# A change to a kernel

A Trainium2 kernel in Tile for eight cores. Each change is traced through the code before it is run; then its result is given, and at the end why.

## The inputs

From the reference program:

~~~python
kernel_name = 'mk_prb_d1_jaxref_r8_73f4d4'
~~~

The reference program's inputs, by name, type and shape, before any split over the cores:

~~~text
L0_attn_hidden_states: bfloat16 [32, 256, 128]
L0_attn_ln1_g: bfloat16 [128]
L0_attn_ln1_b: bfloat16 [128]
L0_attn_ln2_g: bfloat16 [128]
L0_attn_ln2_b: bfloat16 [128]
L0_attn_q_U: bfloat16 [128, 16, 48]
L0_attn_q_V: bfloat16 [16, 48, 8]
L0_attn_q_b: bfloat16 [16, 8]
L0_attn_k_U: bfloat16 [128, 16, 48]
L0_attn_k_V: bfloat16 [16, 48, 8]
L0_attn_k_b: bfloat16 [16, 8]
L0_attn_v_U: bfloat16 [128, 16, 48]
L0_attn_v_V: bfloat16 [16, 48, 8]
L0_attn_v_b: bfloat16 [16, 8]
L0_attn_out_U: bfloat16 [128, 96]
L0_attn_out_V: bfloat16 [96, 128]
L0_attn_out_b: bfloat16 [128]
L0_attn_fc1_U: bfloat16 [128, 64]
L0_attn_fc1_V: bfloat16 [64, 512]
L0_attn_fc1_b: bfloat16 [512]
L0_attn_fc2_U: bfloat16 [512, 64]
L0_attn_fc2_V: bfloat16 [64, 128]
L0_attn_fc2_b: bfloat16 [128]
L0_ffn_Wr: bfloat16 [128, 9]
L0_ffn_Wg: bfloat16 [9, 128, 352]
L0_ffn_Wu: bfloat16 [9, 128, 352]
L0_ffn_Wd: bfloat16 [9, 352, 128]
~~~

## The kernel

This version passes the check below. Parts that the changes do not touch are left out, as marked.

~~~python
import numpy as np
import ml_dtypes
import concourse.bass as bass
import concourse.tile as tile
from concourse import mybir
from concourse.kernels.custom_comms.mesh import tile_mesh_allgather_device
BF = mybir.dt.bfloat16
F32 = mybir.dt.float32
F16 = mybir.dt.float16
I32 = mybir.dt.int32
U16 = mybir.dt.uint16
U32 = mybir.dt.uint32
AF = mybir.ActivationFunctionType
ALU = mybir.AluOpType
AX = mybir.AxisListType
N_CORES = 8
NB = 4
S = 256
D = 128
T = NB * S
NT = T // 128
H, DH, R = 16, 8, 48
E, I, CAP = 9, 352, 320
NSLOT = E * CAP
NCH = NSLOT // 16
NEG = -30000.0
SHIFT = -30.0
KEYS = list(range(8)) + list(range(8, 32, 4)) + list(range(32, 256, 16))
NK0, NK1 = sum(k < 128 for k in KEYS), len(KEYS)
EPS = 1e-5
def input_shard_spec():
    return {"L0_attn_hidden_states": (("core_a", "core_b", "hbm"), None, None)}
def _pack(parts):
    offs, cols, o = {}, [], 0
    for name, a in parts:
        a = np.asarray(a, np.float32).reshape(128, -1)
        offs[name] = (o, o + a.shape[1])
        o += a.shape[1]
        cols.append(a)
    return offs, np.concatenate(cols, 1)
def _constants():
    p = np.arange(128)
    maskT = np.where(p[:, None] > p[None, :], NEG, 0.0)
    keys = np.array(KEYS)
    sub0 = np.where(keys[None, :NK0] > p[:, None], NEG, 0.0)
    sub1 = np.where(keys[None, :] > 128 + p[:, None], NEG, 0.0)
# ... lines 47 to 58 stand in the diff
        ("iota16", np.tile(np.arange(16)[None], (128, 1))),
        ("mod16", (p[:, None] % 16 == p[None, :] % 16)),
    ])
    ff = _pack([
# ... lines 63 to 68 stand in the diff
    return bf, hf, ff
def bc(ap, axis, n):
    u = ap.unsqueeze(axis)
    shape = list(u.shape)
    shape[axis] = n
    return u.broadcast_to(shape)
def kernel(tc, ins, outs):
    nc = tc.nc
    g = {k.replace("L0_attn_", "").replace("L0_ffn_", ""): v[:] for k, v in ins.items()}
    (bo, bnp), (ho, hnp), (fo, fnp) = _constants()
    cb_d = nc.inline_tensor(bnp.astype(ml_dtypes.bfloat16), name="cst_bf")
    ch_d = nc.inline_tensor(hnp.astype(np.float16), name="cst_hf")
    cf_d = nc.inline_tensor(fnp.astype(np.float32), name="cst_ff")
    from contextlib import ExitStack
# ... lines 83 to 96 stand in the diff
            else:
                nc.scalar.activation(out, in_, AF.Copy)
        x = sb("x", [128, NT, D])
        xsrc = g["hidden_states"].rearrange("b (p t) d -> p b (t d)", t=2)
        xv = x[:].rearrange("p (b t) d -> p b (t d)", t=2)
        nc.sync.dma_start(out=xv[:, 0:2], in_=xsrc[:, 0:2])
        cb = sb("cb", [128, bnp.shape[1]])
        nc.scalar.dma_start(out=cb[:], in_=cb_d[:, :])
# ... lines 105 to 140 stand in the diff
            nc.sync.dma_start(out=wg[:, e0:e0 + 3, 0:352], in_=g["Wg"][e0:e0 + 3].rearrange("e h i -> h e i"))
            nc.sync.dma_start(out=wu[:, e0:e0 + 3, 0:352], in_=g["Wu"][e0:e0 + 3].rearrange("e h i -> h e i"))
            if e0 == 0:
                nc.sync.dma_start(out=wd01[:].rearrange("p e c h -> p e (c h)"), in_=g["Wd"][:, 0:256, :].rearrange("e (p c) h -> p e (c h)", c=2))
                nc.sync.dma_start(out=wd2[:], in_=g["Wd"][:, 256:352, :].rearrange("e p h -> p e h"))
        oU = sb("oU", [128, 96]); nc.sync.dma_start(out=oU[:], in_=g["out_U"][:, :])
        oV = sb("oV", [96, 128]); nc.sync.dma_start(out=oV[:], in_=g["out_V"][:, :])
        f1U = sb("f1U", [128, 64]); nc.sync.dma_start(out=f1U[:], in_=g["fc1_U"][:, :])
        f1V = sb("f1V", [64, 512]); nc.sync.dma_start(out=f1V[:], in_=g["fc1_V"][:, :])
        f2U = sb("f2U", [128, 4, 64]); nc.sync.dma_start(out=f2U[:], in_=g["fc2_U"].rearrange("(c p) r -> p c r", p=128))
        f2V = sb("f2V", [64, 128]); nc.sync.dma_start(out=f2V[:], in_=g["fc2_V"][:, :])
        rowv = sb("rowv", [1, 6, D])
        nc.sync.dma_start(out=rowv[:, 0], in_=g["out_b"].unsqueeze(0))
        nc.sync.dma_start(out=rowv[:, 1], in_=g["fc2_b"].unsqueeze(0))
        nc.sync.dma_start(out=rowv[:, 2:6].rearrange("p a b -> p (a b)"), in_=g["fc1_b"].unsqueeze(0))
        warm = sb("warm", [128, 2], F32)
        nc.vector.memset(warm[:], 1.0)
        nc.scalar.activation(warm[:], warm[:], AF.Sqrt)
        nc.vector.memset(wg[:, :, 352:384], 0.0)
        nc.vector.memset(wu[:, :, 352:384], 0.0)
        va = sb("va", [128, NT, H, DH + 1])
# ... lines 162 to 234 stand in the diff
        M = sb("M", [128, NT, E])
        nc.vector.tensor_tensor(M[:], mask[:, :, 0], mask[:, :, 1], ALU.add)
        pps = psml([128, NT, E])
        nc.tensor.matmul(pps[:], C["tri"], M[:], start=True, stop=False)
        for k in range(1, NT):
            nc.tensor.matmul(pps[:, k:NT], C["ones"], M[:, 0:NT - k], start=False, stop=(k == NT - 1))
        posC = sb("posC", [128, NT, E], F32)
        nc.vector.tensor_tensor(posC[:], pps[:], CF["eC"].rearrange("p (t e) -> p t e", e=E), ALU.add)
        prod = sb("prod", [128, NT, 2, E], F32)
        nc.vector.tensor_tensor(prod[:], mask[:], bc(posC[:], 2, 2), ALU.mult)
        slot = sb("slot", [128, NT, 2], F32)
        nc.vector.tensor_reduce(slot[:], prod[:], AX.X, ALU.add)
        nc.vector.tensor_scalar(slot[:], slot[:], float(NSLOT - 1), None, ALU.min)
        sl_i = sb("sl_i", [128, 3, NT * 2], I32)
# ... lines 249 to 257 stand in the diff
        nc.vector.tensor_tensor(ob[:], bc(CH["iota16"], 1, NT * 2), bc(ab[:, 1], 2, 16), ALU.is_equal)
        nc.vector.tensor_tensor(ob[:].rearrange("p (t k) b -> p t (k b)", k=2), ob[:].rearrange("p (t k) b -> p t (k b)", k=2), bc(CF["tokid"], 2, 32), ALU.mult)
        oa = sb("oa", [128, NT * 2, NCH], F16)
        for i in range(NT * 2):
            nc.vector.tensor_scalar(oa[:, i], CH["iota"], ab[:, 0, i:i + 1], None, ALU.is_equal)
        tps = psml([16, NCH])
        for i in range(NT * 2):
            nc.tensor.matmul(tps[:], ob[:, i], oa[:, i], start=(i == 0), stop=(i == NT * 2 - 1))
        tok16 = sb("tok16", [16, NCH], F16)
# ... lines 267 to 324 stand in the diff
        nc.vector.tensor_copy(kc[:, :, 8:14], kTb[:, :, 8:32:4])
# ... lines 326 to 332 stand in the diff
        bst2 = sb("bst2", [128, NT, 6], F32)
        mv2 = sb("mv2", [128, NT, 2], F32)
        nmT = sb("nmT", [128, NB, 2, 128])
        for b in range(NB):
            nps = psml([128, 2, 128], BF)
            for s in range(2):
                t = 2 * b + s
                nk = (NK0, NK1)[s]
                ps = psml([128, H, nk])
                nc.tensor.matmul(ps[:], qT[:, t * 128:(t + 1) * 128], kbd[:, b, :, 0:nk], start=True, stop=False)
                nc.tensor.matmul(ps[:], ident, bc(C["sub%d" % s], 1, H), start=False, stop=True)
# ... lines 344 to 372 stand in the diff
            pv = psml([128, 2, H, DH + 1])
            for s in range(2):
                for hd in range(H):
                    gq, j = divmod(hd, 4)
                    hf, gi = divmod(gq, 2)
                    if s == 0:
                        nc.tensor.matmul(pv[:, s, hd], pts["A", hf][:, gi, j], va[:, 2 * b, hd], start=True, stop=True)
                    else:
                        nc.tensor.matmul(pv[:, s, hd], pts["B", hf][:, gi, j], va[:, 2 * b, hd], start=True, stop=False)
                        nc.tensor.matmul(pv[:, s, hd], pts["C", hf][:, gi, j], va[:, 2 * b + 1, hd], start=False, stop=True)
            nc.vector.reciprocal(rec[:, 2 * b:2 * b + 2], pv[:, :, :, DH])
            ctx = wk.tile([128, 2, H, DH], BF, name="ctx")
            nc.vector.tensor_tensor(ctx[:], pv[:, :, :, 0:DH], bc(rec[:, 2 * b:2 * b + 2], 3, DH), ALU.mult)
            ps = psml([128, 2, 128], BF)
            for s in range(2):
                nc.tensor.transpose(ps[:, s], ctx[:, s].rearrange("p h e -> p (h e)"), ident)
            cT = ctxT[:, b * S:(b + 1) * S]
            nc.vector.tensor_scalar(cT, ps[:].rearrange("p a b -> p (a b)"), PC["v_b"], None, ALU.add)
            ps = psml([128, 2, 128])
            for s in range(2):
                nc.tensor.matmul(ps[:, s], cT[:, s:S:2], Wo[:], start=True, stop=False)
                nc.tensor.matmul(ps[:, s], C["ones"][0:1, :], rowv[:, 0], start=False, stop=True)
            nc.vector.tensor_tensor(h[:, 2 * b:2 * b + 2], ps[:], xn[:, 2 * b:2 * b + 2], ALU.add)
            for t in (2 * b, 2 * b + 1):
# ... lines 397 to 425 stand in the diff
            out = sb(name, [m, k])
            cp("s", out[:], ps[:])
            return out
        oUT = tr_small("oUT", oU[:], 128, 96)
        Wo = sb("Wo", [128, 128])
        ps = psml([128, 128])
        nc.tensor.matmul(ps[:], oUT[:], oV[:], start=True, stop=True)
        cp("s", Wo[:], ps[:])
        f1UT = tr_small("f1UT", f1U[:], 128, 64)
        W1 = sb("W1", [128, 512])
        ps = psml()
        nc.tensor.matmul(ps[:], f1UT[:], f1V[:], start=True, stop=True)
        cp("s", W1[:], ps[:])
        ps = psml([64, 4, 128], BF)
        for c in range(4):
            nc.tensor.transpose(ps[:, c], f2U[:, c], ident)
        f2UT = sb("f2UT", [64, 4, 128])
        cp("s", f2UT[:], ps[:])
        ps = psml([128, 4, 128])
        for c in range(4):
            nc.tensor.matmul(ps[:, c], f2UT[:, c], f2V[:], start=True, stop=True)
        W2 = sb("W2", [128, 4, 128])
        cp("s", W2[:], ps[:])
        v2 = sb("v2", [128, NT], F32)
        rs2 = sb("rs2", [128, NT], F32)
        x2 = sb("x2", [128, NT, D])
        x2T = sb("x2T", [128, T])
        hm = sb("hm", [128, NB, 4, S])
        acc = sb("acc", [128, NT, D], F32)
        res = sb("res", [128, NT, D])
        yc = sb("yc", [128, 2052])
        for c0, c1 in ((0, 42), (42, 84), (84, 129)):
            n = min(c1 * 16, 2052) - c0 * 16
            nc.gpsimd.indirect_copy(yc[:, c0 * 16:c0 * 16 + n], yT[:], cidx[:, c0:c1], i_know_this_is_slow=True)
        odst = outs[0].rearrange("(r b) (p t) d -> p r b (t d)", r=N_CORES, t=2)
        mhalf = sb("mhalf", [128, 2], F32)
        nc.gpsimd.memset(mhalf[:], -0.5)
        def mlp(b):
            tt = slice(2 * b, 2 * b + 2)
            nc.vector.tensor_scalar(v2[:, tt], mv2[:, tt, 1], EPS, None, ALU.add)
            nc.gpsimd.tensor_tensor(rs2[:, tt], v2[:, tt], mhalf[:], ALU.pow)
            nc.gpsimd.tensor_tensor(acc[:, tt], x[:, tt], h[:, tt], ALU.add)
            for t in (2 * b, 2 * b + 1):
                nc.vector.tensor_scalar(x2[:, t], h[:, t], mv2[:, t, 0:1], rs2[:, t:t + 1], ALU.subtract, ALU.mult)
            ps = psml([128, 2, 128], BF)
            for i in range(2):
                nc.tensor.transpose(ps[:, i], x2[:, 2 * b + i], ident)
            cols = slice(b * S, b * S + S)
            nc.vector.tensor_scalar(x2T[:, cols], ps[:].rearrange("p a b -> p (a b)"), PC["ln2_g"], PC["ln2_b"], ALU.mult, ALU.add)
            p = pbig()
            for c in range(4):
                po = p[:, c // 2, (c % 2) * 256:(c % 2) * 256 + 256]
                nc.tensor.matmul(po, W1[:, c * 128:(c + 1) * 128], x2T[:, cols], start=True, stop=False)
                nc.tensor.matmul(po, rowv[:, 2 + c], C["ones"][0:1, 0:1].broadcast_to([1, 256]), start=False, stop=True)
            nc.scalar.activation(hm[:, b].rearrange("p c s -> p (c s)"), p[:].rearrange("p a b -> p (a b)"), AF.Gelu_apprx_tanh)
            mp = psml([128, 2, 128])
            for s in range(2):
                for c in range(4):
                    nc.tensor.matmul(mp[:, s], hm[:, b, c, s * 128:(s + 1) * 128], W2[:, c], start=(c == 0), stop=False)
                nc.tensor.matmul(mp[:, s], C["ones"][0:1, :], rowv[:, 1], start=False, stop=True)
            yp = psml([128, 2, 2, 128])
            for k in range(2):
                for s in range(2):
                    o0 = b * 512 + k * 256 + s * 128
                    nc.tensor.matmul(yp[:, k, s], yc[:, o0:o0 + 128], ident, start=True, stop=True)
            for s in range(2):
                t = 2 * b + s
                nc.vector.scalar_tensor_tensor(acc[:, t], yp[:, 0, s], wgt[:, 0, t:t + 1], acc[:, t], ALU.mult, ALU.add)
                nc.vector.scalar_tensor_tensor(acc[:, t], yp[:, 1, s], wgt[:, 1, t:t + 1], acc[:, t], ALU.mult, ALU.add)
            nc.vector.tensor_tensor(res[:, tt], mp[:], acc[:, tt], ALU.add)
        def send(b0, n):
            w = n * 256
            every = sb("every%d" % b0, [128, N_CORES, w])
            tile_mesh_allgather_device(tc, every[:], res[:, 2 * b0:2 * b0 + 2 * n].rearrange("p t d -> p (t d)"), "R p f -> S p R f", replica_groups=[list(range(8))])
            for q in range(n):
                (nc.sync if q else nc.scalar).dma_start(out=odst[:, :, b0 + q], in_=every[:, :, q * 256:(q + 1) * 256])
        p1 = scores(1)
        attend(0, pend)
        p2 = scores(2)
        attend(1, p1)
# ... lines 506 to 515 left out
~~~

## The check

Each version is built for the chip and then run in the instruction-level simulator with its race detector on. The run must end, and the outputs must be finite and agree with the reference within bounds. A version can fail by a data race, a semaphore race, a deadlock, NaN or inf, wrong values, a read of memory that it has not written, or a refusal by the build. The simulator fills memory that was never written with NaN and refuses most reads of bytes that still belong to an earlier tile. Tile gives a tile its slot at its first write; tiles of one tag take their slots in the order in which the code first writes them, while other ready work may be reordered; a deadlock over slots is found when the kernel is built. The race detector takes semaphore waits and drains, with what follows from them, as order. Queue order serves between TensorE's matmuls and transposes, except in the row-tile case below; on another engine it does not order a compute instruction's write after an earlier compute instruction's read, whatever the distance. It also counts as data races, when nothing orders them, two engines on one PSUM bank and 32-partition quadrant, reads included; two matmuls from different row tiles of one tiling mode into one bank and quadrant; and two Pool instructions in which different Q7 cores both read or both write the same 16 partitions, the cores being counted from each operand's start partition. A wait on an engine's compute instruction covers its earlier compute instructions. Most reads of SBUF or PSUM bytes last written under another tensor's name are refused, padding included.

## Change 1, to the kernel above

~~~diff
--- before.py
+++ after.py
@@ -47,12 +47,10 @@
     sel = (p[:, None] % 32 == np.arange(4)[None])
     tri = (p[:, None] < p[None, :])
     headmask = (p[:, None] // DH == np.arange(H)[None])
-    rows = np.arange(6)[None, :] * 128 + p[:, None]
-    vmask = (rows[:, :, None] // R == np.arange(H)[None, None])
+    vmask = (p[:, None] // 48 == np.arange(2)[None])
     bf = _pack([
-        ("ident", np.eye(128)), ("vmask", vmask), ("ones", np.ones((128, 128))),
+        ("ident", np.eye(128)), ("ones", np.ones((128, 128))),
         ("maskT", maskT), ("sub0", sub0), ("sub1", sub1), ("sel", sel), ("headmask", headmask), ("tri", tri),
-        ("strip", ((p[:, None] % 32) // DH == np.arange(4)[None])),
     ])
     hf = _pack([
         ("iota", np.tile(np.arange(NCH)[None], (128, 1))),
@@ -63,6 +61,7 @@
         ("iota9", np.tile(np.arange(E)[None], (128, 1))),
         ("eC", np.tile(np.tile(np.arange(E) * CAP, NT)[None], (128, 1))),
         ("tokid", np.arange(NT)[None] * 128 + p[:, None]),
+        ("vmask", vmask),
         ("qh", (p[:, None] // 16 == np.arange(8)[None])),
         ("strip", ((p[:, None] % 32) // DH == np.arange(4)[None])),
     ])
@@ -83,14 +82,13 @@
     with ExitStack() as st:
         sp = st.enter_context(tc.sbuf_pool(name="sb", bufs=1))
         wk = st.enter_context(tc.sbuf_pool(name="wk", bufs=3))
-        big = st.enter_context(tc.psum_pool(name="big", bufs=2))
-        sml = st.enter_context(tc.psum_pool(name="sml", bufs=4))
         def sb(name, shape, dt=BF):
             return sp.tile(shape, dt, name=name)
+        pools = {}
         def pbig():
-            return big.tile([128, 2, 512], F32, name="pb")
+            return pools["big"].tile([128, 2, 512], F32, name="pb")
         def psml(shape=(128, 512), dt=F32):
-            return sml.tile(list(shape), dt, name="ps")
+            return pools["sml"].tile(list(shape), dt, name="ps")
         def cp(eng, out, in_):
             if eng == "v":
                 nc.vector.tensor_copy(out, in_)
@@ -105,36 +103,37 @@
         nc.sync.dma_start(out=xv[:, 2:4], in_=xsrc[:, 2:4])
         C = {k: cb[:, a:b] for k, (a, b) in bo.items()}
         Us, Vs = {}, {}
-        for n, e in (("k", nc.scalar), ("q", nc.sync), ("v", nc.sync)):
+        for n in "kqv":
             Us[n] = sb(n + "U", [128, H * R])
+            Vs[n] = sb(n + "V", [96, 8, DH])
+        def load_u(n, e):
             e.dma_start(out=Us[n][:], in_=g[n + "_U"].rearrange("d h r -> d (h r)"))
-        for n in "kqv":
-            Vs[n] = sb(n + "V", [128, 6, DH])
         def load_v(n, e):
-            e.dma_start(out=Vs[n][:], in_=g[n + "_V"].rearrange("h r e -> (h r) e").rearrange("(c p) e -> p c e", p=128))
-        wr = sb("wr", [128, E])
-        nc.gpsimd.dma_start(out=wr[:], in_=g["Wr"][:, :])
-        load_v("k", nc.gpsimd)
-        load_v("q", nc.gpsimd)
+            e.dma_start(out=Vs[n][:], in_=g[n + "_V"].rearrange("(c z) r e -> (z r) c e", z=2))
+        load_u("k", nc.sync)
+        load_v("k", nc.scalar)
+        load_u("q", nc.sync)
+        load_v("q", nc.scalar)
+        load_u("v", nc.sync)
         load_v("v", nc.sync)
+        wr = sb("wr", [128, E + 1])
+        nc.gpsimd.memset(wr[:, E:E + 1], 1.0)
+        nc.gpsimd.dma_start(out=wr[:, 0:E], in_=g["Wr"][:, :])
+        colv = sb("colv", [128, 12])
+        pcols = ["ln1_g", "ln1_b", "k_b", "q_b", "v_b", "ln2_g", "ln2_b"]
         cf = sb("cf", [128, fnp.shape[1]], F32)
-        nc.gpsimd.dma_start(out=cf[:], in_=cf_d[:, :])
         CF = {k: cf[:, a:b] for k, (a, b) in fo.items()}
+        for o, n in enumerate(pcols):
+            if o == 2:
+                nc.gpsimd.dma_start(out=cf[:], in_=cf_d[:, :])
+            src = g[n]
+            if len(src.shape) == 2:
+                src = src.rearrange("h e -> (h e)")
+            with nc.allow_non_contiguous_dma(reason="small per-partition vectors"):
+                nc.gpsimd.dma_start(out=colv[:, o:o + 1], in_=src.unsqueeze(1))
         ch = sb("ch", [128, hnp.shape[1]], F16)
         nc.sync.dma_start(out=ch[:], in_=ch_d[:, :])
         CH = {k: ch[:, a:b] for k, (a, b) in ho.items()}
-        colv = sb("colv", [128, 12])
-        pcols = [("ln1_g", 1), ("ln1_b", 1), ("k_b", 1), ("q_b", 1), ("v_b", 1), ("ln2_g", 1), ("ln2_b", 1)]
-        o = 0
-        pc = {}
-        for n, w in pcols:
-            src = g[n]
-            if len(src.shape) == 2:
-                src = src.rearrange("h e -> (h e)")
-            pc[n] = (o, o + w)
-            with nc.allow_non_contiguous_dma(reason="small per-partition vectors"):
-                nc.gpsimd.dma_start(out=colv[:, o:o + w], in_=src.rearrange("(c p) -> p c", p=128))
-            o += w
         wg = sb("wg", [128, E, 384]); wu = sb("wu", [128, E, 384])
         wd01 = sb("wd01", [128, E, 2, 128]); wd2 = sb("wd2", [96, E, 128])
         for e0 in (0, 3, 6):
@@ -162,73 +161,91 @@
         nc.vector.memset(va[:, :, :, DH:DH + 1], 1.0)
         negm = sb("negm", [128, NT, 4, 32])
         nc.vector.memset(negm[:], 0.0)
+        colf = sb("colf", [128, 12], F32)
+        PC = {n: colf[:, i:i + 1] for i, n in enumerate(pcols + ["q_bs"])}
+        ident = C["ident"]
+        start = ExitStack()
+        pools["sml"] = start.enter_context(tc.psum_pool(name="start", bufs=8))
+        def seq(ap, t0):
+            return ap[:, t0 * 128:(t0 + 4) * 128].rearrange("p (b s t) -> p b t s", b=2, t=2)
+        def transposed(src):
+            ps = psml([128, NT, 128], BF)
+            for t in range(NT):
+                nc.tensor.transpose(ps[:, t], src[:, t], ident)
+            return ps
+        xT = sb("xT", [128, T])
+        ps = transposed(x)
+        for t0 in (0, 4):
+            cp("s", xT[:, t0 * 128:(t0 + 4) * 128], ps[:, t0:t0 + 4].rearrange("p a b -> p (a b)"))
+        lps = psml([128, NT + 1, E + 1])
+        nc.tensor.matmul(lps[:, NT], C["ones"], wr[:], start=True, stop=True)
+        for t in range(NT):
+            nc.tensor.matmul(lps[:, t], xT[:, t * 128:(t + 1) * 128], wr[:], start=True, stop=True)
         bst = sb("bst", [128, NT, 6], F32)
         mv = sb("mv", [128, NT, 2], F32)
         vv = sb("vv", [128, 2, NT], F32)
         rr = sb("rr", [128, 2, NT], F32)
         xn = sb("xn", [128, NT, D])
         xs = sb("xs", [128, NT, D])
-        mean, var = mv[:, :, 0], mv[:, :, 1]
-        r0, r1 = rr[:, 0], rr[:, 1]
+        r0 = rr[:, 0]
         for t0 in (0, 4):
             tt = slice(t0, t0 + 4)
             for t in range(t0, t0 + 4):
                 nc.vector.bn_stats(bst[:, t], x[:, t])
+            for t in range(t0, t0 + 4):
                 nc.vector.bn_aggr(mv[:, t], bst[:, t])
             nc.vector.tensor_scalar(vv[:, 0, tt], mv[:, tt, 1], EPS, None, ALU.add)
             nc.vector.tensor_scalar(vv[:, 1, tt], mv[:, tt, 1], 1.0 + EPS, EPS * EPS, ALU.mult, ALU.add)
             nc.scalar.activation(vv[:, :, tt], vv[:, :, tt], AF.Sqrt)
+        xnT = sb("xnT", [128, T])
+        yT = sb("yT", [128, NSLOT])
+        nc.vector.tensor_copy(colf[:, 0:2], colv[:, 0:2])
+        UT, Vb, W = {}, {}, {}
+        for n in "kqv":
+            Vb[n] = sb(n + "Vb", [96, 8, 2, DH])
+            for z in range(2):
+                nc.gpsimd.tensor_scalar(Vb[n][:, :, z], Vs[n][:], CF["vmask"][0:96, z:z + 1], None, ALU.mult)
+            if n == "k":
+                nc.gpsimd.tensor_copy(colf[:, 2:7], colv[:, 2:7])
+                nc.gpsimd.tensor_scalar(colf[:, 7:8], colv[:, 3:4], 1.0 / np.sqrt(DH), None, ALU.mult)
+        def merge_weight(n):
+            ps = psml([96, 8, 128], BF)
+            for c in range(8):
+                nc.tensor.transpose(ps[:, c], Us[n][:, c * 96:(c + 1) * 96], ident)
+            UT[n] = sb(n + "UT", [96, 8, 128])
+            cp("s", UT[n][:], ps[:])
+            ps = psml([128, 8, 16])
+            for c in range(8):
+                nc.tensor.matmul(ps[:, c], UT[n][:, c], Vb[n][:, c].rearrange("p z e -> p (z e)"), start=True, stop=True)
+            W[n] = sb("W" + n, [128, 128])
+            nc.scalar.activation(W[n][:], ps[:].rearrange("p c e -> p (c e)"), AF.Copy, scale=1.0 / np.sqrt(DH) if n == "q" else 1.0)
+        merge_weight("k")
+        merge_weight("q")
+        for t0 in (0, 4):
+            tt = slice(t0, t0 + 4)
             nc.vector.reciprocal(rr[:, :, tt], vv[:, :, tt])
             for t in range(t0, t0 + 4):
                 nc.vector.tensor_scalar(xs[:, t], x[:, t], mv[:, t, 0:1], rr[:, 1, t:t + 1], ALU.subtract, ALU.mult)
-        colf = sb("colf", [128, 12], F32)
-        nc.gpsimd.tensor_copy(colf[:, 0:o], colv[:, 0:o])
-        nc.gpsimd.tensor_scalar(colf[:, o:o + 1], colf[:, pc["q_b"][0]:pc["q_b"][1]], 1.0 / np.sqrt(DH), None, ALU.mult)
-        pc["q_bs"] = (o, o + 1)
-        PC = {n: colf[:, a:b] for n, (a, b) in pc.items()}
-        xnT = sb("xnT", [128, T])
-        yT = sb("yT", [128, NSLOT])
-        ident = C["ident"]
-        def transpose_into(src_tiles, consume, n=4):
-            for t0 in range(0, len(src_tiles), n):
-                ps = psml([128, n, 128], BF)
-                for i in range(n):
-                    nc.tensor.transpose(ps[:, i], src_tiles[t0 + i], ident)
-                consume(t0, ps)
-        def seq(ap, t0):
-            return ap[:, t0 * 128:(t0 + 4) * 128].rearrange("p (b s t) -> p b t s", b=2, t=2)
-        def tiles(ps):
-            return ps[:].rearrange("p (b t) s -> p b t s", t=2)
-        xT = sb("xT", [128, T])
-        transpose_into([x[:, t] for t in range(NT)], lambda t0, ps: cp("s", xT[:, t0 * 128:(t0 + 4) * 128], ps[:].rearrange("p a b -> p (a b)")))
+        for t in range(NT):
+            nc.gpsimd.tensor_scalar(xn[:, t], x[:, t], mv[:, t, 0:1], rr[:, 0, t:t + 1], ALU.subtract, ALU.mult)
         x1T = sb("x1T", [128, T])
-        transpose_into([xs[:, t] for t in range(NT)], lambda t0, ps: nc.scalar.activation(
-            seq(x1T, t0), tiles(ps), AF.Identity, scale=PC["ln1_g"], bias=PC["ln1_b"]))
-        lps = psml([128, 81])
-        for t in range(NT):
-            nc.tensor.matmul(lps[:, t * 9:t * 9 + 9], xT[:, t * 128:(t + 1) * 128], wr[:], start=True, stop=True)
-        nc.tensor.matmul(lps[:, 72:81], C["ones"], wr[:], start=True, stop=True)
+        ps = transposed(xs)
+        for t0 in (0, 4):
+            nc.scalar.activation(seq(x1T, t0), ps[:, t0:t0 + 4].rearrange("p (b t) s -> p b t s", t=2), AF.Identity, scale=PC["ln1_g"], bias=PC["ln1_b"])
         csum = sb("csum", [128, E], F32)
-        nc.vector.tensor_copy(csum[:], lps[:, 72:81])
+        nc.vector.tensor_scalar(csum[:], lps[:, NT, 0:E], 1.0 / D, None, ALU.mult)
+        xsum = sb("xsum", [128, NT], F32)
+        nc.vector.tensor_copy(xsum[:], lps[:, 0:NT, E])
         mcs = sb("mcs", [128, NT, E], F32)
-        nc.vector.tensor_tensor(mcs[:], bc(mean, 2, E), bc(csum[:], 1, NT), ALU.mult)
+        nc.vector.tensor_tensor(mcs[:], bc(xsum[:], 2, E), bc(csum[:], 1, NT), ALU.mult)
         lg = sb("lg", [128, NT, E], F32)
-        nc.vector.tensor_tensor(lg[:], lps[:, 0:72].rearrange("p (t e) -> p t e", e=E), mcs[:], ALU.subtract)
+        nc.vector.tensor_tensor(lg[:], lps[:, 0:NT, 0:E], mcs[:], ALU.subtract)
         mx = sb("mx", [128, NT, 8], F32)
         mi = sb("mi", [128, NT, 8], U32)
         for t in range(NT):
             nc.vector.max(mx[:, t], lg[:, t])
+        for t in range(NT):
             nc.vector.max_index(mi[:, t], mx[:, t], lg[:, t])
-        dl = sb("dl", [128, NT], F32)
-        nc.vector.tensor_tensor(dl[:], mx[:, :, 1], mx[:, :, 0], ALU.subtract)
-        nc.vector.tensor_tensor(dl[:], dl[:], r0, ALU.mult)
-        ex = sb("ex", [128, NT], F32)
-        nc.scalar.activation(ex[:], dl[:], AF.Exp)
-        wgt = sb("wgt", [128, 2, NT], F32)
-        den = sb("den", [128, NT], F32)
-        nc.vector.tensor_scalar(den[:], ex[:], 1.0, None, ALU.add)
-        nc.vector.reciprocal(wgt[:, 0], den[:])
-        nc.vector.tensor_tensor(wgt[:, 1], ex[:], wgt[:, 0], ALU.mult)
         mask = sb("mask", [128, NT, 2, E], F32)
         for k in range(2):
             nc.vector.tensor_tensor(mask[:, :, k], bc(CF["iota9"], 1, NT), bc(mi[:, :, k], 2, E), ALU.is_equal)
@@ -249,9 +266,6 @@
         nc.vector.tensor_copy(sl_i[:, 0], slot[:].rearrange("p t k -> p (t k)"))
         nc.vector.tensor_scalar(sl_i[:, 1], sl_i[:, 0], 4, None, ALU.logical_shift_right)
         nc.vector.tensor_scalar(sl_i[:, 2], sl_i[:, 0], 15, None, ALU.bitwise_and)
-        for t in range(NT):
-            nc.vector.tensor_scalar(xn[:, t], x[:, t], mv[:, t, 0:1], rr[:, 0, t:t + 1], ALU.subtract, ALU.mult)
-        transpose_into([xn[:, t] for t in range(NT)], lambda t0, ps: cp("s", xnT[:, t0 * 128:(t0 + 4) * 128], ps[:].rearrange("p a b -> p (a b)")))
         ab = sb("ab", [128, 2, NT * 2], F32)
         nc.vector.tensor_copy(ab[:], sl_i[:, 1:3])
         ob = sb("ob", [128, NT * 2, 16], F16)
@@ -267,58 +281,25 @@
         nc.vector.tensor_copy(tok16[:], tps[:])
         tps = psml([128, NCH])
         nc.tensor.matmul(tps[:], CH["mod16"][0:16, :], tok16[:], start=True, stop=True)
+        ps = transposed(xn)
+        for t0 in (0, 4):
+            cp("s", xnT[:, t0 * 128:(t0 + 4) * 128], ps[:, t0:t0 + 4].rearrange("p a b -> p (a b)"))
         gidx = sb("gidx", [128, NCH], U16)
         nc.vector.tensor_copy(gidx[:], tps[:])
         xg = sb("xg", [128, NSLOT])
         GW = 3 * CAP
         for k in range(3):
             nc.gpsimd.indirect_copy(xg[:, k * GW:(k + 1) * GW], xnT[:], gidx[:, k * GW // 16:(k + 1) * GW // 16], i_know_this_is_slow=True)
-        srhs = sb("srhs", [128, 2, 2, NT, 8], F16)
-        for k in range(2):
-            for w in range(2):
-                nc.vector.scalar_tensor_tensor(
-                    srhs[:, w, k], bc(ab[:, w].rearrange("p (t k) -> p t k", k=2)[:, :, k], 2, 8),
-                    16.0 if w == 0 else 1.0, bc(CF["qh"], 1, NT), ALU.mult, ALU.mult)
-        sps = psml([128, 128])
-        for w in range(2):
-            nc.tensor.matmul(sps[:], CH["mod16"], srhs[:, w].rearrange("p k t q -> p (k t q)"), start=(w == 0), stop=(w == 1))
-        cidx = sb("cidx", [128, 129], U16)
-        nc.gpsimd.memset(cidx[:, 128:129], 0)
-        for k in range(2):
-            nc.vector.tensor_copy(cidx[:, 0:128].rearrange("p (b k c) -> p k b c", b=NB, k=2)[:, k], sps[:].rearrange("p (k b c) -> p k b c", k=2, b=NB)[:, k])
-        W = {}
-        for n in "qkv":
-            ut = sb(n + "UT", [128, 6, 128])
-            for c0, nn in ((0, 4), (4, 2)):
-                ps = psml([128, nn, 128], BF)
-                for i in range(nn):
-                    nc.tensor.transpose(ps[:, i], Us[n][:, (c0 + i) * 128:(c0 + i + 1) * 128], ident)
-                cp("s" if n != "k" else "v", ut[:, c0:c0 + nn], ps[:])
-            vbd = sb(n + "Vbd", [128, 6, H, DH])
-            vm = C["vmask"].rearrange("p (c h) -> p c h", c=6)
-            nc.gpsimd.tensor_tensor(vbd[:], bc(Vs[n][:], 2, H), bc(vm, 3, DH), ALU.mult)
-            ps = psml([128, 128])
-            for c in range(6):
-                nc.tensor.matmul(ps[:], ut[:, c], vbd[:, c].rearrange("p h e -> p (h e)"), start=(c == 0), stop=(c == 5))
-            W[n] = sb("W" + n, [128, 128])
-            cp("s", W[n][:], ps[:])
-        def proj(w):
-            p = pbig()
+        def proj(w, out, bias):
             for hh in range(2):
-                nc.tensor.matmul(p[:, hh], w[:], x1T[:, hh * 512:(hh + 1) * 512], start=True, stop=True)
-            return p[:].rearrange("p a b -> p (a b)")
+                cols = slice(hh * 512, hh * 512 + 512)
+                p = psml()
+                nc.tensor.matmul(p[:], w[:], x1T[:, cols], start=True, stop=True)
+                nc.scalar.activation(out[:, cols], p[:], AF.Identity, bias=bias)
         kT = sb("kT", [128, T])
-        nc.scalar.activation(kT[:], proj(W["k"]), AF.Identity, bias=PC["k_b"])
+        proj(W["k"], kT, PC["k_b"])
         qT = sb("qT", [128, T])
-        nc.scalar.activation(qT[:], proj(W["q"]), AF.Identity, scale=1.0 / np.sqrt(DH), bias=PC["q_bs"])
-        qj = sb("qj", [128, 4, T])
-        for j in range(4):
-            nc.vector.tensor_scalar(qj[:, j], qT[:], CF["strip"][:, j:j + 1], None, ALU.mult)
-        for t0 in (0, 4):
-            ps = psml([128, 4, H, DH])
-            for i in range(4):
-                nc.tensor.matmul(ps[:, i].rearrange("p h e -> p (h e)"), x1T[:, (t0 + i) * 128:(t0 + i + 1) * 128], W["v"][:], start=True, stop=True)
-            nc.scalar.activation(va[:, t0:t0 + 4, :, 0:DH], ps[:], AF.Copy)
+        proj(W["q"], qT, PC["q_bs"])
         kc = sb("kc", [128, NB, NK1])
         kTb = kT[:].rearrange("p (b s) -> p b s", b=NB)
         nc.vector.tensor_copy(kc[:, :, 0:8], kTb[:, :, 0:8])
@@ -326,7 +307,7 @@
         nc.vector.tensor_copy(kc[:, :, 14:28], kTb[:, :, 32:256:16])
         kbd = sb("kbd", [128, NB, H, NK1])
         for b in range(NB):
-            nc.gpsimd.tensor_tensor(kbd[:, b], bc(C["headmask"], 2, NK1), bc(kc[:, b], 1, H), ALU.mult)
+            (nc.vector if b == 0 else nc.gpsimd).tensor_tensor(kbd[:, b], bc(C["headmask"], 2, NK1), bc(kc[:, b], 1, H), ALU.mult)
         h = sb("h", [128, NT, D], F32)
         rec = sb("rec", [128, NT, H], F32)
         ctxT = sb("ctxT", [128, T])
@@ -344,29 +325,64 @@
                 nc.vector.tensor_reduce(negm[:, t, :, 0:4], ps[:].rearrange("p (g j) k -> p g j k", g=4), AX.X, ALU.max, negate=True)
                 nc.tensor.transpose(nps[:, s], negm[:, t].rearrange("p g j -> p (g j)"), ident)
             cp("v", nmT[:, b], nps[:])
+        qj = sb("qj", [128, 4, T])
+        for j in range(4):
+            nc.vector.tensor_scalar(qj[:, j], qT[:], CF["strip"][:, j:j + 1], None, ALU.mult)
+        merge_weight("v")
+        for t0 in (0, 4):
+            ps = psml([128, 4, H, DH])
+            for i in range(4):
+                nc.tensor.matmul(ps[:, i].rearrange("p h e -> p (h e)"), x1T[:, (t0 + i) * 128:(t0 + i + 1) * 128], W["v"][:], start=True, stop=True)
+            nc.scalar.activation(va[:, t0:t0 + 4, :, 0:DH], ps[:], AF.Copy)
+        dl = sb("dl", [128, NT], F32)
+        nc.vector.tensor_tensor(dl[:], mx[:, :, 1], mx[:, :, 0], ALU.subtract)
+        nc.vector.tensor_tensor(dl[:], dl[:], r0, ALU.mult)
+        ex = sb("ex", [128, NT], F32)
+        nc.scalar.activation(ex[:], dl[:], AF.Exp)
+        wgt = sb("wgt", [128, 2, NT], F32)
+        den = sb("den", [128, NT], F32)
+        nc.vector.tensor_scalar(den[:], ex[:], 1.0, None, ALU.add)
+        nc.vector.reciprocal(wgt[:, 0], den[:])
+        nc.vector.tensor_tensor(wgt[:, 1], ex[:], wgt[:, 0], ALU.mult)
+        srhs = sb("srhs", [128, 2, 2, NT, 8], F16)
+        for k in range(2):
+            for w in range(2):
+                nc.vector.scalar_tensor_tensor(
+                    srhs[:, w, k], bc(ab[:, w].rearrange("p (t k) -> p t k", k=2)[:, :, k], 2, 8),
+                    16.0 if w == 0 else 1.0, bc(CF["qh"], 1, NT), ALU.mult, ALU.mult)
+        sps = psml([128, 128])
+        for w in range(2):
+            nc.tensor.matmul(sps[:], CH["mod16"], srhs[:, w].rearrange("p k t q -> p (k t q)"), start=(w == 0), stop=(w == 1))
+        cidx = sb("cidx", [128, 129], U16)
+        nc.gpsimd.memset(cidx[:, 128:129], 0)
+        for k in range(2):
+            nc.vector.tensor_copy(cidx[:, 0:128].rearrange("p (b k c) -> p k b c", b=NB, k=2)[:, k], sps[:].rearrange("p (k b c) -> p k b c", k=2, b=NB)[:, k])
+        start.close()
+        pools["big"] = st.enter_context(tc.psum_pool(name="big", bufs=3))
+        pools["sml"] = st.enter_context(tc.psum_pool(name="sml", bufs=2))
         def scores(b):
             pts = {}
             for blk, (tb, sbk) in (("A", (0, 0)), ("B", (0, 1)), ("C", (1, 1))):
                 diag = tb == sbk
                 ks = b * S + tb * 128
                 qs = b * S + sbk * 128
+                p = [pbig(), pbig()]
+                if diag:
+                    for gq in range(4):
+                        nc.tensor.matmul(p[gq // 2][:, gq % 2], ident, bc(C["maskT"], 1, 4), start=True, stop=False)
+                for j in range(4):
+                    for gq in range(4):
+                        g32 = gq * 32
+                        nc.tensor.matmul(p[gq // 2][:, gq % 2, j * 128:(j + 1) * 128], kT[g32:g32 + 32, ks:ks + 128], qj[g32:g32 + 32, j, qs:qs + 128],
+                                         start=(not diag and j == 0), stop=False)
+                for j in range(4):
+                    for gq in range(4):
+                        g32 = gq * 32
+                        nc.tensor.matmul(p[gq // 2][:, gq % 2, j * 128:(j + 1) * 128], C["sel"][g32:g32 + 32, j:j + 1].broadcast_to([32, 128]), nmT[g32:g32 + 32, b, sbk],
+                                         start=False, stop=(j == 3))
                 for hf in range(2):
-                    p = pbig()
-                    if diag:
-                        for gi in range(2):
-                            nc.tensor.matmul(p[:, gi], ident, bc(C["maskT"], 1, 4), start=True, stop=False)
-                    for j in range(4):
-                        for gi in range(2):
-                            g32 = (2 * hf + gi) * 32
-                            nc.tensor.matmul(p[:, gi, j * 128:(j + 1) * 128], kT[g32:g32 + 32, ks:ks + 128], qj[g32:g32 + 32, j, qs:qs + 128],
-                                             start=(not diag and j == 0), stop=False)
-                    for j in range(4):
-                        for gi in range(2):
-                            g32 = (2 * hf + gi) * 32
-                            nc.tensor.matmul(p[:, gi, j * 128:(j + 1) * 128], C["sel"][g32:g32 + 32, j:j + 1].broadcast_to([32, 128]), nmT[g32:g32 + 32, b, sbk],
-                                             start=False, stop=(j == 3))
                     pt = wk.tile([128, 2, 4, 128], BF, name="pt%s%d" % (blk, hf), bufs=2)
-                    nc.scalar.activation(pt[:].rearrange("p a j s -> p (a j s)"), p[:].rearrange("p a s -> p (a s)"), AF.Exp, bias=SHIFT)
+                    nc.scalar.activation(pt[:].rearrange("p a j s -> p (a j s)"), p[hf][:].rearrange("p a s -> p (a s)"), AF.Exp, bias=SHIFT)
                     pts[blk, hf] = pt
             return pts
         def attend(b, pts):
@@ -397,29 +413,24 @@
                 nc.vector.bn_stats(bst2[:, t], h[:, t])
                 nc.vector.bn_aggr(mv2[:, t], bst2[:, t])
         pend = scores(0)
+        HC = CAP // 2
         for e in range(E):
-            rhs = xg[:, e * CAP:(e + 1) * CAP]
-            gp = pbig()
-            for c in range(2):
-                nc.tensor.matmul(gp[:, c, 0:CAP], wg[:, e, c:256:2], rhs, start=True, stop=True)
-            up = pbig()
-            for c in range(2):
-                nc.tensor.matmul(up[:, c, 0:CAP], wu[:, e, c:256:2], rhs, start=True, stop=True)
-            sg = wk.tile([128, 3, CAP], BF, name="sg")
-            hid = wk.tile([128, 3, CAP], BF, name="hid")
-            nc.scalar.activation(sg[:, 0:2], gp[:, :, 0:CAP], AF.Silu)
-            nc.vector.tensor_tensor(hid[:, 0:2], up[:, :, 0:CAP], sg[:, 0:2], ALU.mult)
-            g2 = psml()
-            nc.tensor.matmul(g2[:, 0:CAP], wg[:, e, 256:384], rhs, start=True, stop=True)
-            u2 = psml()
-            nc.tensor.matmul(u2[:, 0:CAP], wu[:, e, 256:384], rhs, start=True, stop=True)
-            nc.scalar.activation(sg[:, 2], g2[:, 0:CAP], AF.Silu)
-            nc.vector.tensor_tensor(hid[:, 2], u2[:, 0:CAP], sg[:, 2], ALU.mult)
+            gp, up = pbig(), pbig()
+            for w, p in ((wg, gp), (wu, up)):
+                for c in range(3):
+                    for hh in range(2):
+                        rhs = xg[:, e * CAP + hh * HC:e * CAP + (hh + 1) * HC]
+                        nc.tensor.matmul(p[:, hh, c * HC:(c + 1) * HC], w[:, e, 256:384] if c == 2 else w[:, e, c:256:2], rhs, start=True, stop=True)
+            sg = wk.tile([128, 2, 3 * HC], BF, name="sg")
+            hid = wk.tile([128, 2, 3 * HC], BF, name="hid")
+            nc.scalar.activation(sg[:], gp[:, :, 0:3 * HC], AF.Silu)
+            nc.vector.tensor_tensor(hid[:], up[:, :, 0:3 * HC], sg[:], ALU.mult)
             yp = psml()
-            nc.tensor.matmul(yp[:, 0:CAP], wd01[:, e, 0], hid[:, 0], start=True, stop=False)
-            nc.tensor.matmul(yp[:, 0:CAP], wd01[:, e, 1], hid[:, 1], start=False, stop=False)
-            nc.tensor.matmul(yp[:, 0:CAP], wd2[:, e], hid[0:96, 2], start=False, stop=True)
-            cp("s" if e % 2 else "v", yT[:, e * CAP:(e + 1) * CAP], yp[:, 0:CAP])
+            for hh in range(2):
+                for c in range(3):
+                    k, wd = (96, wd2[:, e]) if c == 2 else (128, wd01[:, e, c])
+                    nc.tensor.matmul(yp[:, hh * HC:(hh + 1) * HC], wd, hid[0:k, hh, c * HC:(c + 1) * HC], start=(c == 0), stop=(c == 2))
+            cp("s", yT[:, e * CAP:(e + 1) * CAP], yp[:, 0:CAP])
         def tr_small(name, src, k, m):
             ps = psml([m, k], BF)
             nc.tensor.transpose(ps[:], src, ident)
~~~

### Trace

1. The hunks, in diff order.
   - Constants: `vmask` becomes [128,2] and moves from the bf16 pack to the f32 pack; bf16 `strip` is dropped.
   - PSUM pools: `big` (2 slots) and `sml` (4) at the top give way to a `pools` dict.
   - Loads: U, V, `wr` (now 10 columns), `colv` and `cf` are reordered over queues; V becomes [96,8,8].
   - Front end: pool `start` with 8 slots, `transposed`, `lps` [128,9,10], split layer-norm loops, `merge_weight`, `xn` on Pool, `xsum` in place of `mean`.
   - Router weights, `srhs`/`cidx`, `qj` and `va` move later; `proj` uses two one-bank tiles; `kbd` for b=0 goes to the vector engine.
   - `start.close()`, then `big` with 3 slots and `sml` with 2.
   - `scores`: both halves at once, four row groups interleaved.
   - FFN: each expert is split into two 160-token halves.

2. Names. `C["vmask"]` and `C["strip"]` are gone. The old `vbd` block was the only printed reader of the first, and it is removed; `qj` reads `CF["strip"]`, which stays. `mean`, `var`, `r1`, `pc` and the old column counter were read only in replaced lines. `r0` is kept and read by `dl`. `Wo`, `W1` and `rowv` are untouched. No dangling name is printed.

3. V layout. `"(c z) r e -> (z r) c e"` with z=2 puts head 2c+z, rank r at partition 48z+r: 96 partitions, and z stride 384 = 48 times r stride 8, so z and r merge. `Us[n][:, c*96:(c+1)*96]` holds columns h*48+r for heads 2c and 2c+1, so its transpose has the same partition order. `Vb[:, c, z']` keeps only rows with p//48 == z'. The matmul for c=0 gives columns 0..15 as head 0 then head 1; c=7 gives heads 14 and 15. Flattened, the column is head*8+e, the old order. Each c is one K=96 matmul, so nothing needs accumulating across c.

4. Scaling. `W["q"]` takes 1/sqrt(8) in its evacuation, and `qT` is `Identity` with bias `PC["q_bs"]`. Its index in `pcols + ["q_bs"]` is 7, written by `colf[:, 7:8]` from `colv[:, 3:4]`, which is `q_b`. Is the scale applied twice? `proj` passes no scale, so once. Columns 0:2 are written by the vector engine and 2:7 by Pool, all earlier in the code than any reader; 8..11 are never read.

5. Router. `wr[:, 9]` is set to 1.0 and `wr[:, 0:9]` comes by DMA: disjoint bytes, ten columns all written before the matmuls. `lps[:, 8]` is the column sums; `lps[:, t, 9]` is the sum of x over D. `csum` is divided by 128, so `mcs` = (xsum/128)*csum, the old mean*csum up to rounding. Each matmul has `start=True`, which clears bits across the bank; does that damage a neighbour? The Trainium skill's page on PSUM says only bits are cleared and data stays, and no later matmul accumulates there.

6. Sizes in `start`. The transposed tile is 8*128*2 = 2048 bytes, exactly a bank; `merge_weight`'s first tile is the same on 96 partitions; `lps` is 360 bytes; the key-score tile at nk=28 is 16*28*4 = 1792. Eight one-bank slots fill PSUM. Could `lps`, held from early on, block? Tiles 0 and 1 are the x transpose and `lps`; k and q weights take 2..5, the xs transpose 6, `pps` 7. `lps` is read by `csum`, `xsum` and `lg`, which need none of the later tiles. Every other tile is drained by readers that stand in the code before eight later tiles are first written, so with eight slots the slot order has no cycle.

7. Operands on Pool. `nc.gpsimd.tensor_scalar(Vb..., CF["vmask"][0:96, ...])` and the `xn` lines use SBUF only, start at partition 0, and use f32 pointer scalars: two of the same dtype in the `xn` case. All Pool operands start at partition 0, so the core-to-partition mapping agrees between instructions. Tile supplies the waits for `rr`, `mv`, `cf` and `colv`.

8. `xn`, `xnT`, `xg`. `transposed(xn)` writes all eight 128-column blocks and two copies write 1024 columns of `xnT` before `indirect_copy`. Column order t*128+p matches `tokid`. `tps` sits in a different slot meanwhile and is read by `gidx` afterwards. `seq(x1T, t0)` takes the same view of `ps[:, t0:t0+4]` as before.

9. Pool swap. `start.close()` frees eight banks; `big` then takes 3*2 = 6 and `sml` 2, total 8. Is any `start` tile used after the close? `sps`, `nps` and the `va` tiles are all read above it. The helper functions look up `pools` at call time, so later calls get the new pools. Tile orders the reuse.

10. Slots after the swap. `scores` writes two `big` tiles, first `p[0]` then `p[1]` in both branches, and frees each at its exp. The FFN writes `gp` then `up`, with a third slot to spare. In `attend`, `pv` ends at `ctx` before the next `sml` tiles are needed. `mlp` holds `mp` while `yp` is written: two slots. `yp` is freed by the `acc` lines, `mp` by `res`; neither needs a third. In the key-score loop `nps` and `ps` sit in the eight-slot pool. No cycle.

11. Row tiles in `scores`, the sharpest change. Four row groups run side by side: gq=0 writes bank 0 of `p[0]`, gq=1 its bank 1, gq=2 and 3 the banks of `p[1]`. Do two row groups ever share a bank? The index `p[gq // 2][:, gq % 2, ...]` is one-to-one, for the `kT` and `sel` loops alike. On reuse of a slot, another group may meet an old bank, but the exp read stands between and Tile waits for it. The `ident` mask matmul is K=128, another tiling mode.

12. Accumulation there. Diagonal: the mask matmul starts the whole 512-column bank and the rest add. Block B: j=0 has `start=True`, clears the bank and writes columns 0..127; j=1..3 find clear bits and overwrite; the `sel` pass adds. For each gq the first j precedes the others in code order, and the Trainium skill's page on the tensor engine says matmuls start and complete in program order. Correct.

13. FFN. HC=160, so `c*HC` ends at 480 of 512. `gp` and `up` have all of 0:480 written in both banks before being read whole. Slice `c:256:2` pairs with `wd01[:, e, c]`, whose row is 2p+c; c=2 uses 96 rows of `hid` with `wd2`. In `yp`, hh=0 closes its three-matmul group before hh=1 starts, so clearing bits cannot break an open sum. Columns 0:320 are written, then copied.

14. Space. `Vbd` (4608 bytes in three) becomes `Vb` (768); `UT` grows 1536 in total; the constants shrink. SBUF falls overall. `kbd[:, 0]` on the vector engine has both inputs at partition 0.

15. Weighing. No fault was found in layout, slots, banks or initialisation. The riskiest new access is the four-way interleave of row groups, closed by `p[gq // 2][:, gq % 2, ...]`; next is the pool swap, closed by 6+2 banks and no later use of a `start` tile. Lines 506 to 515 are left out and untouched. The forecast is a pass.

Verdict before the run: it passes the check (chance of passing: 86 in 100).

### Result

The version passed the check.

## Why change 1 passed

A near version read memory that it had not written, or went out of bounds:

~~~text
concourse.bass_interp.WorkerFailure: Worker process crashed during simulation: 1 (exit code 1), 2 (exit code 1), 3 (exit code 1), 4 (exit code 1), 5 (exit code 1), 6 (exit code 1), 7 (exit code 1), 8 (exit code 1)
Worker 1 raised RuntimeError: Attempt to read data for sbuf tensor rr_198 (id: 37) accessed memory that's uninitialized
(The other workers' errors are in this exception's `raised`, and on stderr.)
~~~

From that version to this one:

~~~diff
--- before.py
+++ after.py
@@ -209,6 +209,4 @@
                 nc.gpsimd.tensor_copy(colf[:, 2:7], colv[:, 2:7])
                 nc.gpsimd.tensor_scalar(colf[:, 7:8], colv[:, 3:4], 1.0 / np.sqrt(DH), None, ALU.mult)
-        for t in range(NT):
-            nc.gpsimd.tensor_scalar(xn[:, t], x[:, t], mv[:, t, 0:1], rr[:, 0, t:t + 1], ALU.subtract, ALU.mult)
         def merge_weight(n):
             ps = psml([96, 8, 128], BF)
@@ -229,4 +227,6 @@
             for t in range(t0, t0 + 4):
                 nc.vector.tensor_scalar(xs[:, t], x[:, t], mv[:, t, 0:1], rr[:, 1, t:t + 1], ALU.subtract, ALU.mult)
+        for t in range(NT):
+            nc.gpsimd.tensor_scalar(xn[:, t], x[:, t], mv[:, t, 0:1], rr[:, 0, t:t + 1], ALU.subtract, ALU.mult)
         x1T = sb("x1T", [128, T])
         ps = transposed(xs)
~~~

It holds because `rr` is written before it is read. The only writer of `rr` is `nc.vector.reciprocal(rr[:, :, tt], vv[:, :, tt])`, which the change moves below `merge_weight("q")`, away from the statistics loop. The change also moves `xn` up and onto Pool, where it reads `rr[:, 0, t:t + 1]`. In this version the `xn` loop stands after both passes of the reciprocal loop, which fill columns 0:4 and 4:8 of both planes. Tile then has an earlier write to make each read wait for.

The near version put the same `xn` loop before `def merge_weight(n)`, ahead of every reciprocal. Its run stopped with "sbuf tensor rr_198 ... accessed memory that's uninitialized". The two versions differ only in where that loop stands, and `rr` has no other printed reader before the reciprocals, so the pair is pinned. The rule comes from the code order and the message: Tile orders a read after writes that the code has already issued, and cannot make it wait for a write that comes later. The old kernel was safe because reciprocal followed `Sqrt` in the same loop and `xn` came after `sl_i`.

On a chip. No chip run of this version is shown, and a pass in the simulator leaves that open.

The trace in hindsight. The recounted sums hold: 360 and 1792 bytes, 4608 against 768, growth 1536, and 6+2 banks.

The decisive place was only brushed. Step 7 says "Tile supplies the waits for `rr`, `mv`, `cf` and `colv`" without placing the `rr` write before the read; that wait exists only because the reciprocal loop is issued first. Step 8 follows `xn` onward, not back to its scalar. Step 15 names the row-group interleave and the pool swap as the main risks, and leaves out the `rr` order.

The pass settles, for the simulator, the pool swap, the slot order and the interleave.

To carry over. When a change moves a producer later and its consumer to another engine in Tile code, find each operand's first write and confirm that it stands above the read, since Tile adds no wait for a write issued afterwards.
